# A change to a kernel

A Trainium2 kernel in raw Bass. Each change is traced through the code before it is run; then its result is given, and at the end why.

## The inputs

From the reference program:

~~~python
kernel_name = 'mk_vit_tower_d1_tok_img256_r4_5ad12a'
~~~

The reference program's inputs, by name, type and shape:

~~~text
x: float32 [2, 64, 64, 64]
L0_tok_bases: float32 [64, 3]
L0_tok_W_spline: float32 [64, 192]
L0_tok_b_spline: float32 [64]
L0_tok_W_base: float32 [64, 64]
L0_tok_b_base: float32 [64]
L0_attn_g: float32 []
L0_attn_W_uv: float32 [64, 384]
L0_attn_b_uv: float32 [384]
L0_attn_gamma: float32 [2, 128]
L0_attn_beta: float32 [2, 128]
L0_attn_W_o: float32 [128, 64]
L0_attn_b_o: float32 [64]
L0_ffn_ln1_w: float32 [64]
L0_ffn_ln2_w: float32 [64]
L0_ffn_wq: float32 [64, 64]
L0_ffn_wk: float32 [32, 64]
L0_ffn_wv: float32 [32, 64]
L0_ffn_wo: float32 [64, 64]
L0_ffn_router_w: float32 [8, 64]
L0_ffn_w1: float32 [8, 170, 64]
L0_ffn_w2: float32 [8, 64, 170]
L0_ffn_w3: float32 [8, 170, 64]
~~~

## The kernel

This version passes the check below. Parts that the changes do not touch are left out, as marked.

~~~python
from contextlib import ExitStack
import numpy as np
import concourse.bass as bass
from concourse import mybir
F32 = mybir.dt.float32
F32R = mybir.dt.float32r
BF16 = mybir.dt.bfloat16
ALU = mybir.AluOpType
ACT = mybir.ActivationFunctionType
AX = mybir.AxisListType
P = 128
BATCH, SEQ, C = 2, 4096, 64
TILES = BATCH * SEQ // P
BT = SEQ // P
CH = 512
CT = CH // P
CHUNKS = SEQ // CH
GH = 128
NH, NKV, HD = 4, 2, 16
QKV = (NH + 2 * NKV) * HD
ROPED = (NH + NKV) * HD
Q_PARTS = (0, 0, 1, 0, 2, 1)
K_PARTS = (0, 1, 0, 2, 0, 1)
STACK = len(Q_PARTS) * HD
SHIFT = 3
VW = 32
NE, TOPK, EHID = 8, 2, 170
HIDDEN = NE * EHID
HM = -(-HIDDEN // P)
LN_EPS, RMS_EPS, NORM_EPS = 1e-5, 1e-6, 1e-5
def bcast(ap, axis, n):
    a = ap.unsqueeze(axis)
    shape = list(a.shape)
    shape[axis] = n
    return a.broadcast_to(shape)
class Chain:
    def __init__(self, eng, sem):
        self.eng, self.sem, self.n, self.base = eng, sem, 0, None
    def then(self, ins):
        ins.then_inc(self.sem, 1)
        self.n += 1
    def ready(self):
        self.eng.wait_ge(self.sem, self.n if self.base is None else self.base + self.n)
    def enter(self, base):
        self.outer, self.base, self.n = self.n, base, 0
    def leave(self, per, times):
        assert self.n == per, self.n
        self.base, self.n = None, self.outer + per * times
# ... lines 49 to 51 left out
    def sb(self, name, shape, dt=F32):
        return self.ctx.enter_context(self.nc.sbuf_tensor(f"{self.tag}.{name}", shape, dt))
# ... lines 54 to 57 left out
def token_embedding(nc, d, H, XC, scale):
# ... lines 59 to 61 left out
    with ExitStack() as ctx:
# ... lines 63 to 76 left out
        inv = m.sb("inv", [P, TILES])
# ... lines 78 to 88 left out
        dve_chain = m.sem("dve_chain")
# ... lines 90 to 188 left out
def gated_attention(nc, d, H, XC, scale, ident):
    PAIRS = BT // 2
    with ExitStack() as ctx:
# ... lines 192 to 216 left out
        pS = m.ps("pS", [P, 4, 512])
        pO = m.ps("pO", [P, 512])
# ... lines 219 to 222 left out
        pair_made = m.sem("pair_made")
        xT_ready = m.sem("xT_ready")
        xT_made = m.sem("xT_made")
# ... lines 226 to 239 left out
        dve_chain = m.sem("dve_chain")
# ... lines 241 to 334 left out
        def _(pool):
# ... lines 336 to 339 left out
            pool.tensor_tensor(H[:], H[:], bcast(bo[:], 1, TILES), ALU.add).then_inc(bo_added, 1)
            with pool.Fori(0, BATCH) as b:
                with pool.Fori(0, CHUNKS) as c:
# ... lines 343 to 350 left out
                    pool.tensor_tensor(klo[:, bass.ds(c * CH, CH)], k[:], hi.bitcast(F32),
                                       ALU.subtract).then_inc(k_made, 1)
                    chain.leave(2, 0)
        @block.vector
        def _(dve):
            chain = Chain(dve, dve_chain)
            for credit, many in ((vb_made, 1), (q_made, 1), (relu_made, 2), (gated_made, 1), (h_made, 1)):
                dve.sem_inc(credit, many)
# ... lines 359 to 363 left out
            with dve.Fori(0, BATCH) as b:
                with dve.Fori(0, CHUNKS) as c:
                    n = b * CHUNKS + c
                    chain.enter(n * 4 + 2)
                    tiles = bass.ds(b * BT + c * CT, CT)
# ... lines 369 to 372 left out
                    dve.tensor_tensor(pair[:, :, C:2 * C], xn[:], pair[:, :, 0:C],
                                      ALU.subtract).then_inc(pair_made, 1)
                    dve.wait_ge(xT_ready, n + 1)
                    dve.tensor_copy(xT[:], pT).then_inc(xT_made, 1)
                    dve.wait_ge(proj_ready, 3 * n + 3)
                    dve.wait_ge(uv_made, 2 * n + 1)
                    dve.tensor_tensor(vb[:], pV.rearrange("p (t c) -> p t c", c=GH), bcast(bv[:], 1, CT),
                                      ALU.add).then_inc(vb_made, 1)
# ... lines 381 to 386 left out
                    dve.tensor_tensor(qlo[:, bass.ds(c * CH, CH)], q[:], hi.bitcast(F32),
                                      ALU.subtract).then_inc(q_made, 1)
                    chain.leave(4, 0)
                with dve.Fori(0, CHUNKS) as qb:
# ... lines 391 to 399 left out
                    dve.scalar_tensor_tensor(out=gated[:], in0=pO[:], scalar=1.0 / GH,
                                             in1=uT[:, bass.ds(qb * CH, CH)], op0=ALU.mult,
                                             op1=ALU.mult).then_inc(gated_made, 1)
                    dve.wait_ge(y_ready, n + 1)
                    tiles = bass.ds(b * BT + qb * CT, CT)
                    dve.tensor_tensor(H[:, tiles, :], pY[:, 0:CT * C].rearrange("p (t c) -> p t c", c=C),
                                      H[:, tiles, :], ALU.add).then_inc(h_made, 1)
def normed_input(nc, H, XC, X2, inv_rms):
    with ExitStack() as ctx:
# ... lines 409 to 415 left out
        inv = m.sb("inv", [P, TILES])
# ... lines 417 to 419 left out
        dve_chain = m.sem("dve_chain")
# ... lines 421 to 427 left out
        def _(dve):
# ... lines 429 to 431 left out
            dve.tensor_scalar(shifted[:], var[:], LN_EPS, None, ALU.add).then_inc(shifted_made, 1)
            dve.wait_ge(root_made, 1)
            chain.then(dve.reciprocal(inv[:], root[:]))
            chain.ready()
            chain.then(dve.tensor_tensor(X2[:], XC[:], bcast(inv[:], 2, C), ALU.mult))
            chain.then(dve.tensor_tensor(ms[:], var[:], inv[:], ALU.mult))
            chain.ready()
            chain.then(dve.tensor_tensor(ms[:], ms[:], inv[:], ALU.mult))
            chain.ready()
            dve.tensor_scalar(shifted[:], ms[:], RMS_EPS, None, ALU.add).then_inc(shifted_made, 1)
            dve.wait_ge(root_made, 2)
# ... lines 443 to 448 stand in the diff
    with ExitStack() as ctx:
        m = Scope(nc, ctx, "ca")
        wraw = m.sb("wraw", [P, QKV])
        whi = m.sb("whi", [P, QKV], F32R)
        wlo = m.sb("wlo", [P, QKV], F32R)
        woraw = m.sb("woraw", [P, C])
# ... lines 455 to 457 left out
        cos = m.sb("cos", [P, BT, HD])
        sin = m.sb("sin", [P, BT, HD])
        hx = m.sb("hx", [P, CT, C])
        pair = m.sb("pair", [P, CT, 2 * C])
        xT = m.sb("xT", [P, CH], F32R)
        direct = m.sb("direct", [P, CT, NH + NKV, HD])
        turned = m.sb("turned", [P, CT, NH + NKV, HD])
        QK = m.sb("QK", [P, BT, ROPED])
        KS = m.sb("KS", [P, CT, NKV, STACK], BF16)
# ... lines 467 to 473 stand in the diff
        probs = m.sb("probs", [P, 2, NH, CH])
        peaks = m.sb("peaks", [P, CT, NH, CHUNKS])
        peak = m.sb("peak", [P, CT, NH])
        left = m.sb("left", [P, CT, NH])
        shift = m.sb("shift", [P, CT, NH, SHIFT + 1], BF16)
        oT = m.sb("oT", [P, CH])
        inv = m.sb("inv", [P, CT, NH])
        y = m.sb("y", [P, CT, C])
        ypair = m.sb("ypair", [P, CT, 2 * C])
        yT = m.sb("yT", [P, CH], F32R)
        pS = m.ps("pS", [P, 2, 512])
        pM = m.ps("pM", [P, 4, 512])
        pO = m.ps("pO", [P, 512])
        pX = m.ps("pX", [P, 512])
# ... lines 488 to 491 left out
        pair_made = m.sem("pair_made")
        xT_ready = m.sem("xT_ready")
        xT_made = m.sem("xT_made")
        qkv_ready = m.sem("qkv_ready")
        roped = m.sem("roped")
        v_made = m.sem("v_made")
        ks_made = m.sem("ks_made")
        kT_ready = m.sem("kT_ready")
        kT_made = m.sem("kT_made")
        qs_made = m.sem("qs_made")
        qT_ready = m.sem("qT_ready")
        qT_made = m.sem("qT_made")
        raw_ready = m.sem("raw_ready")
        raw_free = m.sem("raw_free")
        shift_made = m.sem("shift_made")
        shiftT_ready = m.sem("shiftT_ready")
        shiftT_made = m.sem("shiftT_made")
        vs_made = m.sem("vs_made")
        scores_ready = m.sem("scores_ready")
        probs_made = m.sem("probs_made")
        weighed = m.sem("weighed")
        o_copied = m.sem("o_copied")
        oT_ready = m.sem("oT_ready")
        y_made = m.sem("y_made")
        yT_ready = m.sem("yT_ready")
        yT_made = m.sem("yT_made")
        wo_ready = m.sem("wo_ready")
        x3_made = m.sem("x3_made")
        dve_chain = m.sem("dve_chain")
# ... lines 521 to 524 left out
        def _(sp):
            for half in (0, C):
                sp.dma_start(wraw[half:half + C, :], d["wqkv"]).then_inc(weights_in, 16)
                sp.dma_start(woraw[half:half + C, :], d["wo"]).then_inc(weights_in, 16)
                sp.dma_start(ln1[half:half + C, :], d["ln1_w"]).then_inc(weights_in, 16)
            sp.dma_start(cos[:], d["cos"]).then_inc(weights_in, 16)
            sp.dma_start(sin[:], d["sin"]).then_inc(weights_in, 16)
        @block.tensor
        def _(pe):
# ... lines 534 to 675 stand in the diff
                s0 = b * FULL
                with act.Fori(0, CHUNKS) as c:
                    n = b * CHUNKS + c
                    gated_wait(roped, n + 1)
# ... lines 680 to 724 stand in the diff
            def gated_wait(sem, value):
                pool.wait_ge(sem, value)
                pool.sem_inc(pool_gate, 1)
            def chained():
                chain.ready()
                if chain.base is not None:
                    pool.sem_inc(pool_gate, 1)
            def stack(src, out, res, parts, signal):
                def block_of(i):
                    return out[:, :, :, i * HD:(i + 1) * HD]
# ... lines 735 to 741 left out
                chain.then(pool.tensor_tensor(res, res, block_of(first[1]), ALU.subtract))
                chained()
# ... lines 744 to 746 left out
                        chain.then(pool.tensor_copy(block_of(i), block_of(first[k])))
                chained()
                pool.sem_inc(signal, 1)
            pool.memset(VA[:], 0.0).then_inc(fills_done, 1)
            pool.wait_ge(fills_done, 1)
            pool.memset(KT[STACK:STACK + SHIFT, :, :], 1.0).then_inc(fills_done, 1)
# ... lines 753 to 758 stand in the diff
                with pool.Fori(0, CHUNKS) as c:
# ... lines 760 to 795 stand in the diff
            chain.then(dve.tensor_scalar(wraw[:], wraw[:], ln1[:, 0:1], None, ALU.mult))
            chain.ready()
            split_weights(dve, chain, wraw[:], whi[:], wlo[:])
            split_weights(dve, chain, woraw[:], wohi[:], wolo[:])
            chain.ready()
            dve.sem_inc(split_done, 1)
            SPLITS = chain.n
            PREP = 6
            TAIL = 11
            def gated_wait(sem, value):
                dve.wait_ge(sem, value)
                dve.sem_inc(dve_gate, 1)
            def chained():
                chain.ready()
                dve.sem_inc(dve_gate, 1)
# ... lines 811 to 830 stand in the diff
                    half = HD // 2
                    for lo, hi in ((0, half), (half, 0)):
                        chain.then(dve.tensor_tensor(turned[:, :, :, lo:lo + half], qk[:, :, :, hi:hi + half],
                                                     bcast(sin[:, own, lo:lo + half], 2, NH + NKV), ALU.mult))
                    chained()
                    chain.then(dve.tensor_tensor(QK[:, own, :].rearrange("p t (h e) -> p t h e", e=HD),
# ... lines 837 to 845 stand in the diff
                        gated_wait(raw_ready, 2 * unit + (k + 1))
                        dve.tensor_reduce(peaks[:, t, 2 * k:2 * k + 2, at].rearrange("p h c -> p (h c)"),
                                          pM[:, 2 * k:2 * k + 2, 0:keys], AX.X, ALU.max).then_inc(raw_free, 1)
                def make_shift(qb):
                    gated_wait(raw_free, 2 * (s0 + before(qb + 1)) + 2)
                    chain.then(dve.tensor_reduce(peak[:], peaks[:, :, :, 0:qb + 1], AX.X, ALU.max, negate=True))
                    chained()
                    chain.then(dve.tensor_copy(shift[:, :, :, 0], peak[:]))
                    chained()
                    chain.then(dve.tensor_tensor(left[:], peak[:], shift[:, :, :, 0], ALU.subtract))
                    chained()
                    chain.then(dve.tensor_copy(shift[:, :, :, 1], left[:]))
                    chained()
                    chain.then(dve.tensor_tensor(left[:], left[:], shift[:, :, :, 1], ALU.subtract))
                    chained()
# ... lines 861 to 911 stand in the diff
        square = m.sb("square", [P, TILES, C])
        ms = m.sb("ms", [P, TILES])
        root = m.sb("root", [P, TILES])
        inv = m.sb("inv", [P, TILES])
        rraw = m.sb("rraw", [P, NE])
# ... lines 917 to 928 left out
        earlier = m.sb("earlier", [P, NE, NE])
# ... lines 930 to 936 left out
        pair_made = m.sem("pair_made")
        xT_ready = m.sem("xT_ready")
        xT_made = m.sem("xT_made")
# ... lines 940 to 944 left out
        dve_chain = m.sem("dve_chain")
# ... lines 946 to 949 left out
        def _(sp):
            for half in (0, C):
                sp.dma_start(rraw[half:half + C, :], d["router"]).then_inc(weights_in, 16)
                sp.dma_start(ln2[half:half + C, :], d["ln2_w"]).then_inc(weights_in, 16)
            sp.dma_start(earlier[:], d["earlier"]).then_inc(weights_in, 16)
        @block.scalar
        def _(act):
# ... lines 957 to 959 left out
            act.activation(prob[:], prob[:], ACT.Exp).then_inc(exp_made, 1)
        @block.tensor
        def _(pe):
            pe.wait_ge(split_done, 1)
            with pe.Fori(0, N) as n:
                pe.wait_ge(pair_made, n + 1)
                for t in range(CT):
                    last = pe.transpose(pT[:, t * P:(t + 1) * P], pair[:, t, :], ident[:])
                last.then_inc(xT_ready, 1)
                pe.wait_ge(xT_made, n + 1)
# ... lines 970 to 976 left out
        def _(pool):
            pool.sem_inc(fT_made, 1)
            with pool.Fori(0, N) as n:
                pool.wait_ge(xT_made, n + 1)
                pool.sem_inc(pool_gate, 1)
                pool.tensor_copy(fT[:, bass.ds(n * CH, CH)], xT[:].bitcast(F32)).then_inc(fT_made, 1)
        @block.vector
        def _(dve):
# ... lines 985 to 996 left out
            dve.tensor_scalar(ms[:], ms[:], 1.0 / C, RMS_EPS, ALU.mult, ALU.add).then_inc(ms_made, 1)
# ... lines 998 to 1000 left out
            before = chain.n
            with dve.Fori(0, N) as n:
                chain.enter(n * 2 + before)
                tiles = bass.ds(n * CT, CT)
# ... lines 1005 to 1008 left out
                dve.tensor_tensor(pair[:, :, C:2 * C], flat[:], pair[:, :, 0:C], ALU.subtract).then_inc(pair_made, 1)
                dve.wait_ge(xT_ready, n + 1)
                dve.wait_ge(fT_made, n + 1)
                dve.sem_inc(dve_gate, 1)
                dve.tensor_copy(xT[:], pT[:]).then_inc(xT_made, 1)
# ... lines 1014 to 1021 left out
            dve.tensor_tensor(prob[:], logits[:], bcast(top[:], 2, NE), ALU.subtract).then_inc(margin_made, 1)
# ... lines 1023 to 1052 left out
def hidden_blocks():
    out = []
    for m in range(HM):
        rows = min(P, HIDDEN - m * P)
        out.append((rows, m * P // EHID, (m * P + rows - 1) // EHID + 1))
    return out
def experts(nc, d, H, X3, fT, weight, out):
# ... lines 1060 to 1062 left out
    with ExitStack() as ctx:
# ... lines 1064 to 1092 left out
        dve_chain = m.sem("dve_chain")
# ... lines 1094 to 1097 left out
        def _(sp):
# ... lines 1099 to 1105 left out
            rows = out.rearrange("b (t p) c -> p (b t) c", p=P)
# ... lines 1107 to 1115 left out
        def _(pe):
            def gated_wait(sem, value):
                pe.wait_ge(sem, value)
                pe.sem_inc(pe_gate, 1)
# ... lines 1120 to 1122 left out
            with pe.Fori(0, N) as n:
                rhs = fT[:, bass.ds(n * CH, CH)]
                def project(k):
                    rows = blocks[k][0]
                    cols = slice(k * P, k * P + rows)
                    gated_wait(act1_made, n * HM + (k + 1))
                    for w in (w1hi, w1lo):
                        last = pe.matmul(pA[0:rows, k % 2, :], w[:, cols], rhs, start=w is w1hi, stop=w is w1lo)
                    last.then_inc(a_ready, 1)
                    gated_wait(hidden_made, n * HM + (k + 1))
                    for w in (w3hi, w3lo):
                        last = pe.matmul(pB[0:rows, k % 2, :], w[:, cols], rhs, start=w is w3hi, stop=w is w3lo)
                    last.then_inc(b_ready, 1)
                def reduce(k):
                    rows, e0, e1 = blocks[k]
# ... lines 1138 to 1154 left out
        def _(act):
            act.sem_inc(act1_made, 2)
            with act.Fori(0, N) as n:
                for k in range(HM):
                    rows = blocks[k][0]
# ... lines 1160 to 1163 left out
        def _(dve):
# ... lines 1165 to 1175 left out
            before = chain.n
            with dve.Fori(0, N) as n:
                chain.enter(n * CT + before)
                for k in range(HM):
                    rows = blocks[k][0]
# ... lines 1181 to 1198 left out
                tiles = bass.ds(n * CT, CT)
# ... lines 1200 to 1202 left out
def program(nc, d, out):
    with ExitStack() as ctx:
# ... lines 1205 to 1209 left out
        identb = m.sb("identb", [P, P], BF16)
        rawmasks = m.sb("rawmasks", [P, 2, P])
        masks = m.sb("masks", [P, 2, P], BF16)
# ... lines 1213 to 1233 left out
def down_blocks(w2):
    rows = np.ascontiguousarray(w2.transpose(0, 2, 1)).reshape(HIDDEN, C)
# ... lines 1236 to 1243 left out
def shape_constants():
# ... lines 1245 to 1249 left out
    row, col = np.arange(P)[:, None], np.arange(P)[None, :]
    masks = np.stack([np.where(row > col, np.float32(-1e30), np.float32(0)),
                      np.where(col > row, np.float32(-1e30), np.float32(0))], axis=1)
    tiled = [np.ascontiguousarray(t.reshape(BT, P, HD).transpose(1, 0, 2)) for t in (cos, sin)]
    earlier = np.tril(np.ones((NE, NE), np.float32), -1)
    return {"earlier": np.ascontiguousarray(np.broadcast_to(earlier, (P, NE, NE))), "cos": tiled[0], "sin": tiled[1], "masks": np.ascontiguousarray(masks.astype(np.float32))}
# ... lines 1256 to 1292 left out
~~~

## The check

Each version is built for the chip and then run in the instruction-level simulator with its race detector on. The run must end, and the outputs must be finite and agree with the reference within bounds. A version can fail by a data race, a semaphore race, a deadlock, NaN or inf, wrong values, a read of memory that it has not written, or a refusal by the build. The simulator fills memory that was never written with NaN and refuses most reads of bytes that still belong to an earlier tile.

## Change 1, to the kernel above

~~~diff
--- before.py
+++ after.py
@@ -443,6 +443,7 @@
             chain.then(dve.reciprocal(inv_rms[:], root[:]))
             chain.ready()
 def causal_attention(nc, d, X2, inv_rms, ident, identb, masks):
+    LASTQ = CHUNKS - 1
     FULL = CHUNKS * (CHUNKS + 1) // 2 * CT
     def before(qb):
         return 2 * qb * (qb + 1)
@@ -467,7 +468,7 @@
         QS = m.sb("QS", [P, 2, CT, NH, STACK], BF16)
         rest = m.sb("rest", [P, CT, NH, HD])
         KT = m.sb("KT", [STACK + SHIFT, NKV, SEQ], BF16)
-        QT = m.sb("QT", [STACK + SHIFT, 2, NH, CH], BF16)
+        QT = m.sb("QT", [STACK + SHIFT, 3, NH, CH], BF16)
         VA = m.sb("VA", [P, BT, NKV, VW])
         VS = m.sb("VS", [P, CT, NKV, VW])
         zeros = m.sb("zeros", [P, CH], BF16)
@@ -534,142 +535,188 @@
             def gated_wait(sem, value):
                 pe.wait_ge(sem, value)
                 pe.sem_inc(pe_gate, 1)
-            pe.sem_inc(qT_ready, 2)
+            pe.sem_inc(qT_ready, 4)
             pe.sem_inc(weighed, CT)
+            pe.sem_inc(xT_ready, 1)
+            pe.sem_inc(qkv_ready, 1)
             pe.wait_ge(weights_in, 128)
             pe.wait_ge(split_done, 1)
             pe.wait_ge(fills_done, 3)
             with pe.Fori(0, BATCH) as b:
                 s0 = b * FULL
-                with pe.Fori(0, CHUNKS) as c:
-                    n = b * CHUNKS + c
-                    pe.wait_ge(pair_made, n + 1)
+                def turn_rows(n):
+                    gated_wait(pair_made, n + 1)
+                    gated_wait(xT_made, n + 1)
                     for t in range(CT):
                         last = pe.transpose(pT[:, t * P:(t + 1) * P], pair[:, t, :], ident[:])
                     last.then_inc(xT_ready, 1)
-                    pe.wait_ge(xT_made, n + 1)
-                    pe.wait_ge(v_made, n + 1)
+                def project(n):
+                    gated_wait(xT_made, n + 2)
+                    gated_wait(v_made, n + 1)
                     for t in range(CT):
                         for w in (whi, wlo):
                             last = pe.matmul(pQ[:, t * QKV:(t + 1) * QKV], xT[:, t * P:(t + 1) * P], w[:],
                                              start=w is whi, stop=w is wlo)
                     last.then_inc(qkv_ready, 1)
-                    pe.wait_ge(ks_made, n + 1)
-                    pe.wait_ge(kT_made, n + 1)
+                def turn_keys(n):
+                    gated_wait(ks_made, n + 1)
+                    gated_wait(kT_made, n + 1)
                     for kv in range(NKV):
                         for t in range(CT):
                             col = (kv * CT + t) * P
                             last = pe.transpose(pK[0:STACK, col:col + P], KS[:, t, kv, :], identb[:])
                     last.then_inc(kT_ready, 1)
+                n0 = b * CHUNKS
+                turn_rows(n0)
+                project(n0)
+                with pe.Fori(1, CHUNKS) as c:
+                    turn_rows(n0 + c)
+                    project(n0 + c)
+                    turn_keys(n0 + c - 1)
+                turn_keys(n0 + LASTQ)
                 gated_wait(kT_made, (b + 1) * CHUNKS + 1)
                 gated_wait(v_made, (b + 1) * CHUNKS + 1)
-                def turn_queries(qb):
+                def turn_queries(qb, half):
                     n = b * CHUNKS + qb
                     gated_wait(qs_made, n + 1)
-                    gated_wait(raw_free, 2 * (s0 + before(qb)) + 2)
-                    bank = pM[:].bitcast(BF16)
-                    for h in range(NH):
+                    gated_wait(qT_made, 2 * n + half + 1)
+                    bank = pX[:].bitcast(BF16)
+                    for h in range(2):
                         for t in range(CT):
-                            col = ((h % 2) * CT + t) * P
-                            last = pe.transpose(bank[0:STACK, h // 2, col:col + P], QS[:, qb % 2, t, h, :], identb[:])
+                            col = (h * CT + t) * P
+                            last = pe.transpose(bank[0:STACK, col:col + P], QS[:, qb % 2, t, 2 * half + h, :],
+                                                identb[:])
                     last.then_inc(qT_ready, 1)
-                    gated_wait(qT_made, n + 1)
-                def raw_scores(qb, c, t, diag=False):
-                    unit = s0 + before(qb) + 4 * c + t
+                def turn_shift(qb, half):
+                    n = b * CHUNKS + qb
+                    gated_wait(shift_made, n + 1)
+                    gated_wait(shiftT_made, 2 * n + half + 1)
+                    bank = pX[:].bitcast(BF16)
+                    for h in range(2):
+                        for t in range(CT):
+                            col = (h * CT + t) * P
+                            last = pe.transpose(bank[STACK:STACK + SHIFT, col:col + P],
+                                                shift[:, t, 2 * half + h, 0:SHIFT], identb[:])
+                    last.then_inc(shiftT_ready, 1)
+                def raw_scores(qb, order, c, t, diag=False):
+                    unit = s0 + before(qb) + order
                     keys = (t + 1) * P if diag else CH
-                    at = c * CH if diag or isinstance(c, int) else None
                     for k in range(2):
                         gated_wait(raw_free, 2 * unit + (k + 1))
                         for h in (2 * k, 2 * k + 1):
-                            rhs = KT[0:STACK, h // 2, at:at + keys] if at is not None else \
+                            rhs = KT[0:STACK, h // 2, c * CH:c * CH + keys] if isinstance(c, int) else \
                                 KT[0:STACK, h // 2, bass.ds(c * CH, CH)]
-                            last = pe.matmul(pM[:, h, 0:keys], QT[0:STACK, qb % 2, h, t * P:(t + 1) * P], rhs,
+                            last = pe.matmul(pM[:, h, 0:keys], QT[0:STACK, qb % 3, h, t * P:(t + 1) * P], rhs,
                                              start=True, stop=not diag)
                             if diag:
                                 last = pe.matmul(pM[:, h, t * P:keys], identb[:], masks[:, 1, :],
                                                  start=False, stop=True)
                         last.then_inc(raw_ready, 1)
-                def scores(qb, c, t, heads, diag=False):
-                    step = s0 + before(qb) + 4 * c + t
+                def scores(qb, order, c, t, heads, diag=False):
+                    step = s0 + before(qb) + order
                     q0 = t * P if diag else 0
-                    static = diag or isinstance(c, int)
                     for h in heads:
-                        gated_wait(probs_made, 4 * step + (h + 1))
-                        lhsT = KT[:, h // 2, (4 * c + t) * P:(4 * c + t + 1) * P] if static else \
+                        gated_wait(probs_made, 4 * step + (h - 1 if qb == LASTQ else h + 1))
+                        out = pM[:, h, :] if qb == LASTQ else pS[:, h % 2, :]
+                        lhsT = KT[:, h // 2, (4 * c + t) * P:(4 * c + t + 1) * P] if isinstance(c, int) else \
                             KT[:, h // 2, bass.ds(c * CH + t * P, P)]
-                        last = pe.matmul(pS[:, h % 2, q0:CH], lhsT, QT[:, qb % 2, h, q0:CH],
-                                         start=True, stop=not diag)
+                        last = pe.matmul(out[:, q0:CH], lhsT, QT[:, qb % 3, h, q0:CH], start=True, stop=not diag)
                         if diag:
-                            last = pe.matmul(pS[:, h % 2, q0:q0 + P], identb[:], masks[:, 0, :],
-                                             start=False, stop=True)
+                            last = pe.matmul(out[:, q0:q0 + P], identb[:], masks[:, 0, :], start=False, stop=True)
                         last.then_inc(scores_ready, 1)
-                def weigh(qb, c, t, diag=False):
-                    step = s0 + before(qb) + 4 * c + t
-                    q0 = t * P if diag else 0
+                def weigh(qb, order, slot, q0=0):
+                    step = s0 + before(qb) + order
                     gated_wait(vs_made, step + 1)
                     gated_wait(probs_made, 4 * step + 6)
                     for h in range(NH):
-                        last = pe.matmul(pO[VW * h:VW * h + VW, q0:CH], VS[:, t, h // 2, :],
-                                         probs[:, t % 2, h, q0:CH], start=False, stop=False,
+                        last = pe.matmul(pO[VW * h:VW * h + VW, q0:CH], VS[:, slot, h // 2, :],
+                                         probs[:, slot % 2, h, q0:CH], start=False, stop=False,
                                          skip_group_check=True)
                     last.then_inc(weighed, 1)
-                turn_queries(0)
-                for t in range(CT):
-                    raw_scores(0, 0, t, diag=True)
-                for qb in range(CHUNKS):
-                    n = b * CHUNKS + qb
-                    ahead = qb + 1 < CHUNKS
-                    if qb == 0:
-                        turn_shift(pe, gated_wait, pM, shift, identb, shift_made, shiftT_ready, n)
-                    gated_wait(shiftT_made, n + 1)
-                    if ahead:
-                        turn_queries(qb + 1)
-                    gated_wait(o_copied, n + 1)
-                    pe.matmul(pO[:], zeros[:, 0:P], zeros[:], start=True, stop=False, skip_group_check=True)
-                    if qb:
-                        with pe.Fori(0, qb) as c:
-                            for t in range(CT):
-                                scores(qb, c, t, (0, 1))
-                                if t:
-                                    weigh(qb, c, t - 1)
-                                scores(qb, c, t, (2, 3))
-                                if ahead:
-                                    raw_scores(qb + 1, c, t)
-                            weigh(qb, c, CT - 1)
-                    for t in range(CT):
-                        scores(qb, qb, t, (0, 1), diag=True)
-                        if t:
-                            weigh(qb, qb, t - 1, diag=True)
-                        scores(qb, qb, t, (2, 3), diag=True)
-                        if ahead:
-                            raw_scores(qb + 1, qb, t)
-                    weigh(qb, qb, CT - 1, diag=True)
-                    if ahead:
-                        for t in range(CT):
-                            raw_scores(qb + 1, qb + 1, t, diag=True)
-                    gated_wait(o_copied, n + 2)
-                    gated_wait(x3_made, n + 1)
+                def turn_output(qb):
+                    gated_wait(o_copied, b * CHUNKS + qb + 2)
                     for t in range(CT):
                         last = pe.transpose(pX[:, t * P:(t + 1) * P], oT[:, t * P:(t + 1) * P], ident[:])
                     last.then_inc(oT_ready, 1)
-                    if ahead:
-                        turn_shift(pe, gated_wait, pM, shift, identb, shift_made, shiftT_ready, n + 1)
-                    gated_wait(y_made, n + 1)
+                def turn_y(qb):
+                    gated_wait(y_made, b * CHUNKS + qb + 1)
                     for t in range(CT):
                         last = pe.transpose(pX[:, t * P:(t + 1) * P], ypair[:, t, :], ident[:])
                     last.then_inc(yT_ready, 1)
-                    gated_wait(yT_made, n + 1)
+                def project_y(qb):
+                    gated_wait(yT_made, b * CHUNKS + qb + 1)
                     for t in range(CT):
                         for w in (wohi, wolo):
                             last = pe.matmul(pX[:, t * C:(t + 1) * C], yT[:, t * P:(t + 1) * P], w[:],
                                              start=w is wohi, stop=w is wolo)
                     last.then_inc(wo_ready, 1)
+                for qb in (0, 1):
+                    for half in range(2):
+                        turn_queries(qb, half)
+                gated_wait(qT_made, 2 * (b * CHUNKS) + 5)
+                for t in range(CT):
+                    raw_scores(0, t, 0, t, diag=True)
+                for qb in range(CHUNKS):
+                    n = b * CHUNKS + qb
+                    ahead = qb + 1 < CHUNKS
+                    side = [(raw_scores, (qb + 1, t, qb + 1, t, True)) for t in range(CT)] + \
+                        [(raw_scores, (qb + 1, CT + t, qb, t)) for t in range(CT)] if ahead else []
+                    def maxima_work(units):
+                        for f, args in side[:units]:
+                            f(*args)
+                        del side[:units]
+                    if not ahead:
+                        gated_wait(raw_free, 2 * (s0 + FULL) + 2)
+                    else:
+                        gated_wait(qT_made, 2 * n + 5)
+                    maxima_work(1)
+                    gated_wait(x3_made, n + (qb == 0))
+                    turn_shift(qb, 0)
+                    maxima_work(1)
+                    turn_shift(qb, 1)
+                    maxima_work(1)
+                    gated_wait(shiftT_made, 2 * n + 3)
+                    gated_wait(o_copied, n + 1)
+                    pe.matmul(pO[:], zeros[:, 0:P], zeros[:], start=True, stop=False, skip_group_check=True)
+                    for o in range(CT):
+                        t = CT - 1 - o
+                        scores(qb, o, qb, t, (0, 1), diag=True)
+                        if o:
+                            weigh(qb, o - 1, o - 1, (t + 1) * P)
+                        scores(qb, o, qb, t, (2, 3), diag=True)
+                        maxima_work(2 if o else 1)
+                        if qb and o == 0:
+                            turn_output(qb - 1)
+                        if qb and o == 1:
+                            turn_y(qb - 1)
+                        if qb and o == 2:
+                            project_y(qb - 1)
+                        if qb + 2 < CHUNKS and o >= 2:
+                            if o == 2:
+                                gated_wait(x3_made, n + 1)
+                            turn_queries(qb + 2, o - 2)
+                    if qb:
+                        with pe.Fori(0, qb) as c:
+                            for t in range(CT):
+                                order = 4 * c + CT + t
+                                scores(qb, order, c, t, (0, 1))
+                                weigh(qb, order - 1, (t - 1) % CT)
+                                scores(qb, order, c, t, (2, 3))
+                                if ahead:
+                                    raw_scores(qb + 1, order + CT, c, t)
+                    weigh(qb, CT * (qb + 1) - 1, CT - 1)
+                gated_wait(x3_made, (b + 1) * CHUNKS)
+                turn_output(LASTQ)
+                turn_y(LASTQ)
+                project_y(LASTQ)
+                gated_wait(x3_made, (b + 1) * CHUNKS + 1)
         @block.scalar
         def _(act):
             def gated_wait(sem, value):
                 act.wait_ge(sem, value)
                 act.sem_inc(act_gate, 1)
-            for credit, many in ((v_made, 1), (kT_made, 1), (probs_made, 2), (o_copied, 1)):
+            for credit, many in ((v_made, 1), (kT_made, 1), (qT_made, 1), (shiftT_made, 1), (probs_made, 2),
+                                 (o_copied, 1)):
                 act.sem_inc(credit, many)
             act.wait_ge(fills_done, 3)
             with act.Fori(0, BATCH) as b:
@@ -680,45 +727,44 @@
                     act.activation(VA[:, bass.ds(c * CT, CT), :, 0:HD],
                                    pQ.rearrange("p (t n) -> p t n", n=QKV)[:, :, ROPED:QKV]
                                    .rearrange("p t (k e) -> p t k e", e=HD), ACT.Copy).then_inc(v_made, 1)
-                    gated_wait(kT_ready, n + 1)
+                    gated_wait(kT_ready, n + 2)
                     act.activation(KT[0:STACK, :, bass.ds(c * CH, CH)],
                                    pK[0:STACK, :].rearrange("p (k n) -> p k n", n=CH),
                                    ACT.Copy).then_inc(kT_made, 1)
-                def take_queries(qb):
-                    gated_wait(qT_ready, b * CHUNKS + qb + 3)
-                    act.activation(QT[0:STACK, qb % 2, :, :].rearrange("p h n -> p (h n)"),
-                                   pM[0:STACK, 0:2, :].bitcast(BF16).rearrange("p a n -> p (a n)"),
-                                   ACT.Copy).then_inc(qT_made, 1)
-                def take_shift(qb):
-                    gated_wait(shiftT_ready, b * CHUNKS + qb + 1)
-                    act.activation(QT[STACK:STACK + SHIFT, qb % 2, :, :].rearrange("p h n -> p (h n)"),
-                                   pM[STACK:STACK + SHIFT, 0:2, :].bitcast(BF16).rearrange("p a n -> p (a n)"),
-                                   ACT.Copy).then_inc(shiftT_made, 1)
-                def exps(qb, c, t, diag=False):
-                    step = s0 + before(qb) + 4 * c + t
-                    q0 = t * P if diag else 0
+                def take(ready, value, made, rows, qb, half):
+                    gated_wait(ready, value)
+                    act.activation(QT[rows, qb % 3, 2 * half:2 * half + 2, :].rearrange("p h n -> p (h n)"),
+                                   pX[rows, :].bitcast(BF16), ACT.Copy).then_inc(made, 1)
+                def take_queries(qb, half):
+                    take(qT_ready, 2 * (b * CHUNKS + qb) + half + 5, qT_made, slice(0, STACK), qb, half)
+                def take_shift(qb, half):
+                    take(shiftT_ready, 2 * (b * CHUNKS + qb) + half + 1, shiftT_made,
+                         slice(STACK, STACK + SHIFT), qb, half)
+                def exps(qb, order, slot, q0=0):
+                    step = s0 + before(qb) + order
                     gated_wait(weighed, step + (CT - 1))
                     for h in range(NH):
                         act.wait_ge(scores_ready, 4 * step + (h + 1))
-                        act.activation(probs[:, t % 2, h, q0:CH], pS[:, h % 2, q0:CH], ACT.Exp,
+                        src = pM[:, h, :] if qb == LASTQ else pS[:, h % 2, :]
+                        act.activation(probs[:, slot % 2, h, q0:CH], src[:, q0:CH], ACT.Exp,
                                        scale=float(HD) ** -0.5).then_inc(probs_made, 1)
-                take_queries(0)
+                for qb in (0, 1):
+                    for half in range(2):
+                        take_queries(qb, half)
                 for qb in range(CHUNKS):
-                    if qb == 0:
-                        take_shift(0)
-                    if qb + 1 < CHUNKS:
-                        take_queries(qb + 1)
+                    for half in range(2):
+                        take_shift(qb, half)
+                    for o in range(CT):
+                        exps(qb, o, o, (CT - 1 - o) * P)
+                        if qb + 2 < CHUNKS and o >= 2:
+                            take_queries(qb + 2, o - 2)
                     if qb:
                         with act.Fori(0, qb) as c:
                             for t in range(CT):
-                                exps(qb, c, t)
-                    for t in range(CT):
-                        exps(qb, qb, t, diag=True)
+                                exps(qb, 4 * c + CT + t, t)
                     gated_wait(weighed, s0 + before(qb + 1) + CT)
                     gated_wait(oT_ready, b * CHUNKS + qb + 1)
                     act.activation(oT[:], pO[:], ACT.Copy).then_inc(o_copied, 1)
-                    if qb + 1 < CHUNKS:
-                        take_shift(qb + 1)
         @block.gpsimd
         def _(pool):
             chain = Chain(pool, pool_chain)
@@ -753,6 +799,7 @@
             pool.wait_ge(fills_done, 2)
             pool.memset(VA[:, :, :, HD:HD + 1], 1.0).then_inc(fills_done, 1)
             pool.sem_inc(oT_ready, 1)
+            pool.sem_inc(kT_ready, 1)
             PER = 8
             with pool.Fori(0, BATCH) as b:
                 s0 = b * FULL
@@ -760,36 +807,38 @@
                     chain.enter(b * (2 * CHUNKS * PER) + c * PER)
                     n = b * CHUNKS + c
                     gated_wait(roped, n + 1)
+                    gated_wait(kT_ready, n + 1)
                     stack(QK[:, bass.ds(c * CT, CT), NH * HD:ROPED].rearrange("p t (h e) -> p t h e", e=HD),
                           KS[:], rest[:, :, 0:NKV, :], K_PARTS, ks_made)
                     chain.leave(PER, 0)
                 def stack_queries(qb):
                     chain.enter(b * (2 * CHUNKS * PER) + (CHUNKS + qb) * PER)
-                    gated_wait(qT_ready, b * CHUNKS + qb + 1)
+                    gated_wait(qT_ready, 2 * (b * CHUNKS + qb) + 2)
                     stack(QK[:, qb * CT:(qb + 1) * CT, 0:NH * HD].rearrange("p t (h e) -> p t h e", e=HD),
                           QS[:, qb % 2, :, :, :], rest[:], Q_PARTS, qs_made)
                     chain.leave(PER, 0)
-                def stage_values(qb, c, t):
-                    gated_wait(weighed, s0 + before(qb) + 4 * c + t + 1)
-                    tile = 4 * c + t if isinstance(c, int) else None
-                    src = VA[:, tile, :, :] if tile is not None else VA[:, bass.ds(c * CT + t, 1), :, :]
-                    dst = VS[:, t, :, :] if tile is not None else VS[:, t:t + 1, :, :]
-                    pool.tensor_copy(dst, src).then_inc(vs_made, 1)
-                stack_queries(0)
-                stack_queries(1)
+                def stage_values(qb, order, c, t, slot):
+                    gated_wait(weighed, s0 + before(qb) + order + 1)
+                    if isinstance(c, int):
+                        pool.tensor_copy(VS[:, slot, :, :], VA[:, 4 * c + t, :, :]).then_inc(vs_made, 1)
+                    else:
+                        pool.tensor_copy(VS[:, slot:slot + 1, :, :],
+                                         VA[:, bass.ds(c * CT + t, 1), :, :]).then_inc(vs_made, 1)
+                for qb in range(3):
+                    stack_queries(qb)
                 for qb in range(CHUNKS):
+                    for o in range(CT):
+                        stage_values(qb, o, qb, CT - 1 - o, o)
                     if qb:
                         with pool.Fori(0, qb) as c:
                             for t in range(CT):
-                                stage_values(qb, c, t)
-                    if qb + 2 < CHUNKS:
-                        stack_queries(qb + 2)
-                    for t in range(CT):
-                        stage_values(qb, qb, t)
+                                stage_values(qb, 4 * c + CT + t, c, t, t)
+                    if qb + 3 < CHUNKS:
+                        stack_queries(qb + 3)
         @block.vector
         def _(dve):
             chain = Chain(dve, dve_chain)
-            for credit, many in ((raw_free, 2), (x3_made, 1)):
+            for credit, many in ((raw_free, 2), (x3_made, 1), (xT_made, 1)):
                 dve.sem_inc(credit, many)
             dve.memset(zeros[:], 0.0)
             dve.wait_ge(weights_in, 128)
@@ -811,20 +860,22 @@
             with dve.Fori(0, BATCH) as b:
                 s0 = b * FULL
                 c0 = b * (CHUNKS * (PREP + TAIL)) + SPLITS
-                with dve.Fori(0, CHUNKS) as c:
-                    n = b * CHUNKS + c
-                    chain.enter(c0 + c * PREP)
+                def split(c):
                     tiles = bass.ds(b * BT + c * CT, CT)
-                    own = bass.ds(c * CT, CT)
                     chain.then(dve.tensor_tensor(hx[:], X2[:, tiles, :], bcast(inv_rms[:, tiles], 2, C), ALU.mult))
                     chained()
+                    gated_wait(xT_ready, b * CHUNKS + c + 1)
                     chain.then(dve.tensor_copy(pair[:, :, 0:C].bitcast(F32R), hx[:]))
                     chained()
                     dve.tensor_tensor(pair[:, :, C:2 * C], hx[:], pair[:, :, 0:C],
                                       ALU.subtract).then_inc(pair_made, 1)
-                    gated_wait(xT_ready, n + 1)
+                def take_rows(c):
+                    gated_wait(xT_ready, b * CHUNKS + c + 2)
+                    gated_wait(qkv_ready, b * CHUNKS + c + 1)
                     dve.tensor_copy(xT[:], pT).then_inc(xT_made, 1)
-                    gated_wait(qkv_ready, n + 1)
+                def rope(c):
+                    own = bass.ds(c * CT, CT) if not isinstance(c, int) else slice(c * CT, (c + 1) * CT)
+                    gated_wait(qkv_ready, b * CHUNKS + c + 2)
                     qk = pQ.rearrange("p (t n) -> p t n", n=QKV)[:, :, 0:ROPED].rearrange(
                         "p t (h e) -> p t h e", e=HD)
                     chain.then(dve.tensor_tensor(direct[:], qk, bcast(cos[:, own, :], 2, NH + NKV), ALU.mult))
@@ -837,9 +888,21 @@
                                                  direct[:], turned[:], ALU.add))
                     chained()
                     dve.sem_inc(roped, 1)
+                chain.enter(c0)
+                split(0)
+                chain.leave(2, 0)
+                with dve.Fori(0, LASTQ) as c:
+                    chain.enter(c0 + 2 + c * PREP)
+                    take_rows(c)
+                    split(c + 1)
+                    rope(c)
                     chain.leave(PREP, 0)
-                def maxima(qb, c, t, diag=False):
-                    unit = s0 + before(qb) + 4 * c + t
+                chain.enter(c0 + 2 + LASTQ * PREP)
+                take_rows(LASTQ)
+                rope(LASTQ)
+                chain.leave(4, 0)
+                def maxima(qb, order, c, t, diag=False):
+                    unit = s0 + before(qb) + order
                     keys = (t + 1) * P if diag else CH
                     at = slice(c, c + 1) if isinstance(c, int) else bass.ds(c, 1)
                     for k in range(2):
@@ -861,51 +924,60 @@
                     chain.then(dve.tensor_copy(shift[:, :, :, 2], left[:]))
                     chained()
                     dve.sem_inc(shift_made, 1)
+                def normalise(qb):
+                    gated_wait(oT_ready, b * CHUNKS + qb + 2)
+                    o = pX[:].rearrange("p (t h e) -> p t h e", h=NH, e=VW)
+                    chain.then(dve.reciprocal(inv[:], o[:, :, :, HD]))
+                    chained()
+                    chain.then(dve.tensor_tensor(y[:].rearrange("p t (h e) -> p t h e", e=HD), o[:, :, :, 0:HD],
+                                                 bcast(inv[:], 3, HD), ALU.mult))
+                    chained()
+                    chain.then(dve.tensor_copy(ypair[:, :, 0:C].bitcast(F32R), y[:]))
+                    chained()
+                    chain.then(dve.tensor_tensor(ypair[:, :, C:2 * C], y[:], ypair[:, :, 0:C], ALU.subtract))
+                    chained()
+                    dve.sem_inc(y_made, 1)
+                def take_y(qb):
+                    gated_wait(yT_ready, b * CHUNKS + qb + 1)
+                    dve.tensor_copy(yT[:], pX[:]).then_inc(yT_made, 1)
+                def add_y(qb):
+                    gated_wait(wo_ready, b * CHUNKS + qb + 1)
+                    tiles = bass.ds(b * BT + qb * CT, CT)
+                    chain.then(dve.tensor_tensor(X2[:, tiles, :], pX[:, 0:CT * C].rearrange("p (t c) -> p t c", c=C),
+                                                 X2[:, tiles, :], ALU.add))
+                    chained()
+                    dve.sem_inc(x3_made, 1)
                 chain.enter(c0 + CHUNKS * PREP)
                 for t in range(CT):
-                    maxima(0, 0, t, diag=True)
+                    maxima(0, t, 0, t, diag=True)
                 make_shift(0)
                 for qb in range(CHUNKS):
-                    n = b * CHUNKS + qb
-                    if qb + 1 < CHUNKS:
+                    ahead = qb + 1 < CHUNKS
+                    if ahead:
+                        for t in range(CT):
+                            maxima(qb + 1, t, qb + 1, t, diag=True)
+                    if qb:
+                        normalise(qb - 1)
+                    if ahead:
+                        for t in range(2):
+                            maxima(qb + 1, CT + t, qb, t)
+                    if qb:
+                        take_y(qb - 1)
+                    if ahead:
+                        for t in range(2, CT):
+                            maxima(qb + 1, CT + t, qb, t)
+                    if qb:
+                        add_y(qb - 1)
+                    if ahead:
                         if qb:
                             with dve.Fori(0, qb) as c:
                                 for t in range(CT):
-                                    maxima(qb + 1, c, t)
-                        for t in range(CT):
-                            maxima(qb + 1, qb, t)
-                        for t in range(CT):
-                            maxima(qb + 1, qb + 1, t, diag=True)
+                                    maxima(qb + 1, 4 * c + (2 * CT + t), c, t)
                         make_shift(qb + 1)
-                    gated_wait(oT_ready, n + 2)
-                    o = pX[:].rearrange("p (t h e) -> p t h e", h=NH, e=VW)
-                    chain.then(dve.reciprocal(inv[:], o[:, :, :, HD]))
-                    chained()
-                    chain.then(dve.tensor_tensor(y[:].rearrange("p t (h e) -> p t h e", e=HD), o[:, :, :, 0:HD],
-                                                 bcast(inv[:], 3, HD), ALU.mult))
-                    chained()
-                    chain.then(dve.tensor_copy(ypair[:, :, 0:C].bitcast(F32R), y[:]))
-                    chained()
-                    chain.then(dve.tensor_tensor(ypair[:, :, C:2 * C], y[:], ypair[:, :, 0:C], ALU.subtract))
-                    chained()
-                    dve.sem_inc(y_made, 1)
-                    gated_wait(yT_ready, n + 1)
-                    dve.tensor_copy(yT[:], pX[:]).then_inc(yT_made, 1)
-                    gated_wait(wo_ready, n + 1)
-                    tiles = bass.ds(b * BT + qb * CT, CT)
-                    chain.then(dve.tensor_tensor(X2[:, tiles, :], pX[:, 0:CT * C].rearrange("p (t c) -> p t c", c=C),
-                                                 X2[:, tiles, :], ALU.add))
-                    chained()
-                    dve.sem_inc(x3_made, 1)
+                normalise(LASTQ)
+                take_y(LASTQ)
+                add_y(LASTQ)
                 chain.leave(CHUNKS * TAIL, 0)
-def turn_shift(pe, gated_wait, pM, shift, identb, shift_made, shiftT_ready, n):
-    gated_wait(shift_made, n + 1)
-    bank = pM[:].bitcast(BF16)
-    for h in range(NH):
-        for t in range(CT):
-            col = ((h % 2) * CT + t) * P
-            last = pe.transpose(bank[STACK:STACK + SHIFT, h // 2, col:col + P], shift[:, t, h, 0:SHIFT], identb[:])
-    last.then_inc(shiftT_ready, 1)
 def routing(nc, d, X3, ident, fT, weight):
     with ExitStack() as ctx:
         m = Scope(nc, ctx, "ro")
~~~

### Trace

1. Hunks in order.
- `LASTQ` = 7 is added. `QT` grows from 2 to 3 slots.
- PE: credits qT_ready 4, xT_ready 1, qkv_ready 1. The projection is pipelined (`turn_rows`, `project`, `turn_keys`). Query and shift transposes go to `pX` in halves. Diagonal tiles come first, in reverse. For qb 7 the scores use `pM`. Output work is deferred into the next qb.
- ACT: credits qT_made and shiftT_made 1. `kT_ready` is waited at n+2, `take` reads `pX`, `exps` takes order and slot.
- Pool: credit kT_ready 1, three early `stack_queries`, new staging order.
- DVE: credit xT_made 1; `split`, `take_rows`, `rope`; maxima interleaved with `normalise`, `take_y`, `add_y`. The global `turn_shift` is removed, and its callers go too.

2. Projection counts.
- `turn_rows(n)` waits xT_made n+1 (credit 1 plus n copies), so pT is free.
- `project(n)` waits xT_made n+2 and v_made n+1, so xT is filled and pQ was drained by ACT. ACT itself waited for `roped`, so DVE had read pQ too.
- `take_rows(c)` waits qkv_ready n+1: the projection before it has finished reading xT.
- `split(c)` waits xT_ready n+1 before writing `pair`: the earlier transposes are complete.
- `hx` is rewritten in split(c+1) with no direct wait on the earlier subtract. take_rows(c) waits xT_ready n+2, which needs pair_made from that subtract. Closed.

3. Can the skewed loop deadlock? PE runs rows0, project0, rows1, project1, keys0. DVE runs split0, take0, split1, rope0, take1.
- rows1 needs pair_made 2 and xT_made 2; split1 and take0 both precede rope0.
- project1 needs xT_made 3 (take1, whose qkv_ready 2 is project0) and v_made 2 (ACT after rope0).
- keys0 needs ks_made 1 and kT_made 1 (the credit). ACT then passes kT_ready 2.
- Tail: take7 follows rows7 and project6; rope7 and keys7 follow project7. No cycle.

4. KS reuse: Pool waits kT_ready n+1 (credit 1 plus n transposes) before stacking. For n=0 its own credit meets it; a PE increment cannot come earlier, because it needs ks_made. Closed.

5. The lines placing pT, pQ and pK are left out, and the four printed PSUM tensors already take 2+4+1+1 = 8 banks, so these are aliases. Could two of them share a bank, which the skew would break? The version before already wrote pT for n+1 without waiting on kT_made or v_made of n, and wrote pQ for n+1 without waiting for the key copy of n. Sharing would have raced in a version that passes. Against the attention banks, batch 1 begins after the last `weigh` (probs_made 4*step+6, all exps read), o_copied, and `gated_wait(x3_made, (b + 1) * CHUNKS + 1)`. Every bank is idle there. At the other end PE waits kT_made and v_made at (b+1)*8+1 before touching pX or pM.

6. DVE chain. split has 2 links, rope 4. 2 + 7*6 + 4 = 48 = 8*PREP, and the last enter is c0+44. make_shift has 6, normalise 4, add_y 1: 11 = TAIL, eight of each. The assertions hold. Pool keeps 8 links per stack, queries in order 0, 1, 2, 3 and on.

7. Queries. qT_ready has credit 4.
- `stack_queries` waits 2n+2 = 4+2(n-1), so the QS user at n-2 is done.
- `take_queries` waits 2n+half+5 = 4+2n+half+1.
- `turn_queries` waits qT_made 2n+half+1, which means the previous half was taken out.
- Batch 1, qb 0: 17 = 1+16. Pool's stack 2 waits 6 = 4+2, after turn_queries(0). Stack qb+3 waits for turn_queries(qb+1), issued in trip qb-1 or earlier. No cycle.

8. QT slots. take_queries(qb+2) writes slot (qb-1)%3. Its readers, scores(qb-1) and raw_scores(qb-1), precede the transpose on PE, and by the Trainium skill's TensorE page matmuls complete in program order. qT_ready from the later transpose therefore covers them. Rows 96:99 are written by take_shift after every scores(qb-3), and raw_scores reads only rows 0:96.

9. pX is the contended bank; each handover in turn.
- Before turn_shift(qb,0): qT_made 2n+5 covers takes through qb+1 (n=1: 7 = 1+6; n=6: 17 = 1+16). x3_made n covers add_y(qb-2). At qb 0 the wait is n+1, so batch 1 waits 9 = 1+8.
- turn_shift(qb,1) waits shiftT_made 2n+2; then 2n+3 precedes turn_output(qb-1).
- turn_y waits y_made, project_y waits yT_made, and turn_queries(qb+2,0) waits x3_made n+1 (n=1: 2 = 1+1).
- At qb 7 there are no queries; the last use was project_y(5), and x3_made 7 = 1+6 covers it. After the loop x3_made 8 = 1+7, then turn_output(7).
ACT and DVE never hold the bank together.

10. Interleave with DVE at qb=1. PE: u0, shift half, u1, shift half, u2, scores o0, u3, output, u4 u5, turn_y, u6 u7, project_y, wait x3. DVE: u0-u3, normalise, u4 u5, take_y, u6 u7, add_y. u5 needs u4 reduced, and normalise needs only the output transpose issued before. u7 needs u6 reduced, behind take_y, whose turn_y is already issued. add_y follows project_y. No cycle. On ACT, the shift takes precede exps and each query take follows exps(o=2) or exps(o=3), matching PE.

11. Raw units. The side list holds 8, and the calls offer 3+1+2+2+2 = 10, so all are issued. The Fori uses order+CT = 4c+8+t on PE and 4c+(2*CT+t) on DVE. The total is 4*qb+8 = before(qb+2)-before(qb+1). The single `shift` buffer is rewritten by make_shift(qb+1) only after raw_ready of units issued behind turn_shift(qb,1). Closed.

12. Scores, exps, weigh, values. Diagonal o uses t=3-o and q0=t*128 everywhere; `weigh(qb, o - 1, o - 1, (t + 1) * P)` is the previous q0. The first Fori trip weighs order 3, slot (-1)%4=3, q0 0; the last weigh is order 4(qb+1)-1, slot 3. Pool puts tile 4qb+3-o in slot o. weighed step+1 frees VS after four steps, and step+3 frees probs after two.

13. qb 7 in pM. probs_made 4*step+h-1 = 2 + 4(step-1)+h+1, so bank h of the previous step has been read. Entry waits raw_free 2*(s0+144)+2, all maxima. The return to raw_scores in batch 1 is covered by the final weigh. The mask matmul adds onto a bank opened with start=True by the matmul just before it.

14. Late buffers. `ypair` is rewritten after yT_ready, `yT` after wo_ready, and `oT` after oT_ready n+1 = turn_output(qb-1). pO is zeroed after o_copied n+1.

15. Legality and space. `take` moves 2*512 bf16 from a 2 KiB bank, starting at partition 0 or 96. The transposes keep the operand forms of the old ones. QT adds 4096 bytes per partition; the full total cannot be formed, though the printed attention buffers come to roughly 100 KB of the approximately 208 KiB usable.

16. Forecast: no fault was found. The riskiest new access is turn_shift(qb,0) writing pX after queries and output work. It is closed by `gated_wait(qT_made, 2 * n + 5)` with `gated_wait(x3_made, n + (qb == 0))`. The residual doubt is the unprinted aliases and the space total.

Verdict before the run: it passes the check (chance of passing: 87 in 100).

### Result

The version passed the check.

## Why change 1 passed

A near version failed with a data race:

~~~text
PsumBankConflict: PSUM bank conflict (core 0): PE WRITE(ca.pX) and the earlier DVE READ(ca.pX) both use PSUM bank 7, partitions 0-31, and nothing orders them: the earlier instruction is DVE instruction #902 and engine PE is only synchronized with DVE instructions through #901.
Prior Instruction I-11181 : DVE TensorTensor out=[dt.float32@all.XC_set:R[DVE_tmp_11188][[4096, 128], [1, 256]]] in=[dt.float32@ca.pX_set:[[512, 128], [1, 256]], dt.float32@all.XC_set:R[DVE_tmp_11188][[4096, 128], [1, 256]]] op=AluOpType.add  update:S[ca.dve_chain]++1
[cut]
~~~

From that version to this one:

~~~diff
--- before.py
+++ after.py
@@ -706,4 +706,5 @@
                                     raw_scores(qb + 1, order + CT, c, t)
                     weigh(qb, CT * (qb + 1) - 1, CT - 1)
+                gated_wait(x3_made, (b + 1) * CHUNKS)
                 turn_output(LASTQ)
                 turn_y(LASTQ)
~~~

The tightest place is the handover of `pX` right after the loop over qb. `add_y(6)` on DVE reads `pX`, then `turn_output(LASTQ)` on PE overwrites it. The wait inside `turn_output` is `o_copied`, which comes from ACT and says nothing about `add_y(6)`. The line that orders the pair is `gated_wait(x3_made, (b + 1) * CHUNKS)`: for b=0 the value is 8, the credit of 1 plus the seven adds of qb 0 to 6.

The near version lacks exactly that line. Its message names a PE write to `ca.pX` against a DVE TensorTensor with op add that reads `ca.pX` and increments `ca.dve_chain`, which is `add_y`. PE had reached only #901, likely the `yT` copy seen through `yT_made`, and the add is #902. The message does not print qb; the missing line makes `add_y(6)` likely.

Earlier adds are covered by `gated_wait(x3_made, n + 1)` at o == 2 or by `gated_wait(x3_made, n + (qb == 0))` in the next trip. After qb 7 no next trip exists.

The deciding rule is in the message: accesses by two engines to one PSUM bank and partitions must be ordered. The Trainium skill's PSUM page agrees and calls such an overlap a `PSUM_COLLISION` hardware error. Before this change, PE waited for `x3_made` at n+1 ahead of every output transpose.

The trace in hindsight. The forecast was right. Step 9 decided it: it walked the `pX` handovers and recounted the one after the loop as "x3_made 8 = 1+7, then turn_output(7)", the line whose absence broke the near version. Step 16 named another `pX` write, `turn_shift(qb,0)`, as the riskiest; its two waits do close it. 

Step 5 inferred the aliasing of `pT`, `pQ` and `pK` from left-out lines, and step 15 could not form the space total; the pass settles both for this build and the simulator.

To carry over. When one PSUM bank is handed round several engines and its work is deferred into the next loop trip, check the peeled copy after the loop separately: it needs its own wait on the last reader from the final trip, unless a wait before it already covers that reader.
